# A change to a kernel

A Trainium2 kernel in raw Bass for eight cores. Each change is traced through the code before it is run; then its result is given, and at the end why.

## The inputs

From the reference program:

~~~python
kernel_name = 'mk_vit_tower_cls_d1_tok_img768_r4_4e0fca'
~~~

The reference program's inputs, by name, type and shape, before any split over the cores:

~~~text
x: float32 [64, 224, 224, 3]
cls_tok: float32 [1, 1, 192]
L0_tok_W: float32 [192, 768]
L0_tok_b: float32 [192]
L0_tok_cls_token: float32 [1, 1, 192]
L0_tok_pos_embed: float32 [1, 197, 192]
L0_attn_W_attn: float32 [192, 576]
L0_attn_b_attn: float32 [576]
L0_attn_W_proj: float32 [192, 192]
L0_attn_b_proj: float32 [192]
L0_ffn_phi: float32 [64, 16, 192]
L0_ffn_ln_g: float32 [64, 192]
L0_ffn_ln_b: float32 [64, 192]
L0_ffn_w1: float32 [64, 192, 384]
L0_ffn_b1: float32 [64, 384]
L0_ffn_w2: float32 [64, 384, 192]
L0_ffn_b2: float32 [64, 192]
~~~

## The kernel

This version passes the check below. Parts that the changes do not touch are left out, as marked.

~~~python
from contextlib import ExitStack
import concourse.bass as bass
from concourse import mybir
F32 = mybir.dt.float32
F32R = mybir.dt.float32r
ALU = mybir.AluOpType
ACT = mybir.ActivationFunctionType
AX = mybir.AxisListType
def vit_tower(
    nc: bass.Bass,
    xT_in: bass.AP,
    WT_in: bass.AP,
    pos_in: bass.AP,
    tok_in: bass.AP,
    Wqk_in: bass.AP,
    Wv_in: bass.AP,
    W_proj: bass.AP,
    b_proj: bass.AP,
    phiT_in: bass.AP,
    gT_in: bass.AP,
    bT_in: bass.AP,
    w1_in: bass.AP,
# ... lines 23 to 26 left out
):
    B, _, KC, TOK = xT_in.shape
    EMB = WT_in.shape[2]
    TT = TOK // 2
    TE = TT + TT % 2
    HEADS = 12
    HS = EMB // HEADS
    HG = 4
    GROUPS = HEADS // HG
    FC = 96
    NX = 2 * w1_in.shape[0]
    SJ = phiT_in.shape[2]
    SLOTS = 128 * SJ
    NPX = SLOTS // NX
    HID = w1_in.shape[3]
    HC = HID // 128
    CAUS = 3 * TT
    LOADED = pos_in.shape[0]
    SCALE = float(HS) ** -0.5
    FAR = 1.0e30
    EPS = 1e-5
    EPS_NORM = 1e-6
    PAIRS = NX // 2
    NW1, NW2 = 6, 5
    REST = EMB - 128
    YW = EMB + 1
    GE = NX // SJ
    assert TOK == 2 * TT and REST == 64 and GE % 2 == 0 and EMB == 2 * FC
    assert GE * NPX == 128 and B * NPX == 128 and B == 8
    ctx = ExitStack()
    with ctx:
        def sb(name, shape, dtype=F32):
            return ctx.enter_context(nc.sbuf_tensor(name, shape, dtype))
        def sbp(phase, name, shape, dtype=F32):
            return phase.enter_context(nc.sbuf_tensor(name, shape, dtype))
        def sem(name):
            return ctx.enter_context(nc.semaphore(name))
        def wait_past(eng, signal, value):
            if value > 0:
                eng.wait_ge(signal, value)
        ctx.enter_context(nc.allow_non_contiguous_dma(reason="rows of a token's features or of a patch"))
        ct_d = nc.dram_tensor("combine_scratch", (B, 128, SJ * TOK), F32, kind="Internal").ap()
        ps = ctx.enter_context(nc.psum_tensor("ps", [128, 8, 512], F32))
# ... lines 70 to 76 left out
        ew1 = [sb("ew1_0", [128, 3, HID])]
        early = [sb(f"early{u}", [128, max(KC * TOK, 3 * HID, 2 * HC * EMB)]) for u in range(3)]
        h2_all = sb("h2_all", [TT, B, 2, EMB])
        ein = [sb(f"ein{j}", [128, GE * YW]) for j in range(SJ)]
# ... lines 81 to 88 left out
        phase_a = ExitStack()
        ctx.enter_context(phase_a)
        mask = sbp(phase_a, "mask", [TT, CAUS])
        WT = early[0][:, 0:KC * EMB].rearrange("p (k e) -> p k e", k=KC)
        wqk = sbp(phase_a, "wqk", [LOADED, 2, GROUPS, 128])
        wv = sbp(phase_a, "wv", [LOADED, 2, EMB])
        wproj = sbp(phase_a, "wproj", [128, GROUPS, EMB])
        phiT = sbp(phase_a, "phiT", [FC, 2, SJ, 128])
        bproj = sbp(phase_a, "bproj", [LOADED, EMB])
# ... lines 98 to 107 left out
        st1 = sbp(phase_a, "st1", [TT, 2, 6])
        mv1 = sbp(phase_a, "mv1", [TT, 2, 2])
        ve1 = sbp(phase_a, "ve1", [TT, 2])
        rs1 = sbp(phase_a, "rs1", [TT, 2])
        xn1 = sbp(phase_a, "xn1", [LOADED, 2, EMB])
        xn1T = sbp(phase_a, "xn1T", [FC + 1, 2, TOK])
        qk_twice = sbp(phase_a, "qk_twice", [128, 2, GROUPS, TOK])
        q_high = sbp(phase_a, "q_high", [128, GROUPS, TOK], F32R)
        qT = sbp(phase_a, "qT", [128, GROUPS, TOK], F32R)
        k_high = sbp(phase_a, "k_high", [128, GROUPS, HG, TOK], F32R)
        k_rest = sbp(phase_a, "k_rest", [128, GROUPS, HG, TOK], F32R)
        vaug = sbp(phase_a, "vaug", [TT, 2, HEADS, 2 * HS])
        S = sbp(phase_a, "S", [TT, HEADS, CAUS])
        mn = sbp(phase_a, "mn", [TT, 2, HEADS])
        PT = sbp(phase_a, "PT", [TT, 3, HEADS, TT])
        den = sbp(phase_a, "den", [128, GROUPS, TOK])
        onT = sbp(phase_a, "onT", [128, GROUPS, TOK])
        st2 = sbp(phase_a, "st2", [TT, 2, 6])
        mv2 = sbp(phase_a, "mv2", [TT, 2, 2])
        ve2 = sbp(phase_a, "ve2", [TT, 2])
        rs2 = sbp(phase_a, "rs2", [TT, 2])
        xn2_all = sbp(phase_a, "xn2", [TT, 4, EMB + 1])
        def LT(i):
            return LT_all[i % 2]
        def Td(i):
            return Td_all[i % 2]
        def xn2(i):
            return xn2_all[:, 2 * (i % 2):2 * (i % 2) + 2, :]
        xn2T = sbp(phase_a, "xn2T", [FC, 2, TOK])
        slot_max = sbp(phase_a, "slot_max", [128, SJ])
        E = sbp(phase_a, "E", [TT, 2, SLOTS])
        rz = sbp(phase_a, "rz", [128, SJ])
        w1_loaded = [sem(f"w1_loaded{u}") for u in range(NW1)]
        w2_loaded = [sem(f"w2_loaded{u}") for u in range(NW2)]
        x_loaded = [sem(f"x_loaded{u}") for u in range(2)]
        WT_loaded = sem("WT_loaded")
        pos_loaded = sem("pos_loaded")
        wqk_loaded = sem("wqk_loaded")
        wv_loaded = sem("wv_loaded")
        phi_loaded = sem("phi_loaded")
        wproj_loaded = sem("wproj_loaded")
        cols_loaded = sem("cols_loaded")
        bproj_loaded = sem("bproj_loaded")
        pool_set = sem("pool_set")
        ident_set = sem("ident_set")
        mask_set = sem("mask_set")
        keys_cleared = sem("keys_cleared")
        dve_set = sem("dve_set")
        parity_ready = sem("parity_ready")
        rest_sign_ready = sem("rest_sign_ready")
        posb_ready = sem("posb_ready")
        phisq_ready = sem("phisq_ready")
        phisum_ready = sem("phisum_ready")
        phieps_ready = sem("phieps_ready")
        phirs_ready = sem("phirs_ready")
        phin_ready = sem("phin_ready")
        phisq = E[0:FC, :, :].rearrange("p c (j q) -> p c j q", j=SJ)
        posadd = xn1[:, :, :]
        def load_x(eng, i):
            eng.dma_start(xT[i % 2], xT_in[i]).then_inc(x_loaded[i % 2], 16)
        def load_w1(eng, p):
            eng.dma_start(ew1[p % NW1][:, :, :], w1_in[p]).then_inc(w1_loaded[p % NW1], 16)
        def load_w2(eng, p):
            eng.dma_start(ew2[p % NW2][:, :, :, :], w2_in[p]).then_inc(w2_loaded[p % NW2], 16)
        def setup_sp(sp):
            load_x(sp, 0)
            sp.dma_start(posb[:, :, :], pos_in).then_inc(pos_loaded, 16)
            sp.dma_start(wqk[:, :, :, :], Wqk_in).then_inc(wqk_loaded, 16)
            sp.dma_start(phiT[:, :, :, :], phiT_in).then_inc(phi_loaded, 16)
            load_x(sp, 1)
            sp.dma_start(wproj[:, :, :], W_proj).then_inc(wproj_loaded, 16)
        def setup_act(act):
            act.dma_start(WT[:, :, :], WT_in).then_inc(WT_loaded, 16)
            act.dma_start(posadd, tok_in).then_inc(pos_loaded, 16)
            act.dma_start(wv[:, :, :], Wv_in).then_inc(wv_loaded, 16)
            act.dma_start(bproj[:, :], b_proj).then_inc(bproj_loaded, 16)
            for dst, src in ((gT, gT_in), (bT, bT_in), (b1T, b1T_in)):
                act.dma_start(dst[:, :, :], src).then_inc(cols_loaded, 16)
# ... lines 186 to 191 left out
            pool.wait_ge(pool_set, 5)
            pool.affine_select(out=ident[:, :], in_=ident[:, :], compare_op=ALU.not_equal, fill=1.0,
                               base=0, pattern=[[-1, 128]], channel_multiplier=1).then_inc(ident_set, 1)
            for c in (0, 2):
                m = mask[:, c * TT:(c + 1) * TT]
                pool.affine_select(out=m, in_=m, compare_op=ALU.is_ge, fill=FAR, base=0,
                                   pattern=[[-1, TT]], channel_multiplier=1).then_inc(mask_set, 1)
            pool.memset(k_high[:, :, :, :].bitcast(F32), 0.0).then_inc(keys_cleared, 1)
            pool.memset(k_rest[:, :, :, :].bitcast(F32), 0.0).then_inc(keys_cleared, 1)
        def setup_phi_pool(pool):
            pool.wait_ge(phieps_ready, 1)
            pool.tensor_tensor(phirs[:, :, :].rearrange("f c p -> f (c p)"),
                               phisum[:, :, :].rearrange("f c p -> f (c p)"),
                               minus_half[0:FC, :], ALU.pow).then_inc(phirs_ready, 1)
        def setup_dve(dve):
            dve.memset(vaug[:, :, :, :], 1.0)
            dve.memset(xn1T[FC:FC + 1, 0, :], 1.0)
            dve.memset(xn2_all[:, :, EMB:], 1.0).then_inc(dve_set, 1)
            dve.wait_ge(ident_set, 1)
            dve.tensor_reduce(parity[:, :], ident[:, :].rearrange("p (s u r) -> p s u r", s=4, u=2)[:, :, 1, :],
                              AX.XY, ALU.add).then_inc(parity_ready, 1)
            dve.wait_ge(parity_ready, 1)
            dve.tensor_scalar(rest_sign[:, :], parity[:, :], -2.0, 1.0, ALU.mult, ALU.add).then_inc(rest_sign_ready, 1)
            dve.wait_ge(pos_loaded, 32)
            dve.tensor_tensor(posb[0:TT, :, :], posb[0:TT, :, :], posadd[0:TT, :, :], ALU.add).then_inc(posb_ready, 1)
        def setup_norms_act(act):
            act.wait_ge(phi_loaded, 16)
            for c in range(2):
                act.activation(phisq[:, c, :, :], phiT[:, c, :, :], ACT.Square).then_inc(phisq_ready, 1)
        def setup_norms_dve(dve):
            dve.wait_ge(phisq_ready, 2)
            for c in range(2):
                dve.tensor_reduce(phisum[:, c, :], phisq[:, c, :, :].rearrange("f j (p n) -> f p j n", p=NPX),
                                  AX.XY, ALU.add).then_inc(phisum_ready, 1)
            dve.wait_ge(phisum_ready, 2)
            dve.tensor_scalar(phisum[:, :, :], phisum[:, :, :], EPS_NORM, None, ALU.add).then_inc(phieps_ready, 1)
        def setup_phi_dve(dve):
            dve.wait_ge(phirs_ready, 1)
            for c in range(2):
                v_ = phiT[:, c, :, :].rearrange("f j (p n) -> f j p n", p=NPX)
                dve.tensor_tensor(v_, v_, phirs[:, c, :].unsqueeze(1).unsqueeze(3).broadcast_to([FC, SJ, NPX, GE]),
                                  ALU.mult).then_inc(phin_ready, 1)
        Z_ready = sem("Z_ready")
        h_ready = sem("h_ready")
# ... lines 236 to 245 left out
        q_high_ready = sem("q_high_ready")
        q_split = sem("q_split")
        k_high_ready = sem("k_high_ready")
        k_split = sem("k_split")
        k_split_pool = sem("k_split_pool")
        v_ready = sem("v_ready")
        v_copied = sem("v_copied")
        S_ready = sem("S_ready")
        S_masked = sem("S_masked")
        mn_ready = sem("mn_ready")
        P_ready = sem("P_ready")
        PT_ready = sem("PT_ready")
        PT_copied = sem("PT_copied")
        O_ready = sem("O_ready")
        rden_ready = sem("rden_ready")
        den_moved = sem("den_moved")
        onT_ready = sem("onT_ready")
        proj_ready = sem("proj_ready")
        h2_ready = sem("h2_ready")
        st2_ready = sem("st2_ready")
        mv2_ready = sem("mv2_ready")
        ve2_ready = sem("ve2_ready")
        rs2_ready = sem("rs2_ready")
        xn2_ready = sem("xn2_ready")
        xn2T_ready = sem("xn2T_ready")
        xn2T_copied = sem("xn2T_copied")
        LT_ready = sem("LT_ready")
        LT_copied = sem("LT_copied")
        smax_ready = sem("smax_ready")
        tpart_ready = sem("tpart_ready")
        tpartT_ready = sem("tpartT_ready")
# ... lines 277 to 286 left out
        CT_stored = [sem(f"CT_stored{u}") for u in range(2)]
        Xs_ready = sem("Xs_ready")
        rz_ready = sem("rz_ready")
        xs_ready = sem("xs_ready")
        ein_loaded = [sem(f"ein_loaded{j}") for j in range(SJ)]
        smax_last_ready = sem("smax_last_ready")
        Td_last_ready = sem("Td_last_ready")
        TdT_last_ready = sem("TdT_last_ready")
        E_last_ready = sem("E_last_ready")
        LAST = B - 1
        LAST_TURN_BANK = (5, 0, 1, 2)
        def seg(bank, width=TOK):
            return ps[:, bank, 0:2 * width].rearrange("p (c t) -> p c t", c=2)
        def head_keys(dst, g):
            return dst[32 * g:32 * (g + 1), :, g, :]
        SUM_ROWS = [HS + r % HS for r in range(2 * HS)]
        def weigh_bank(i, j):
            return 3 if j < 2 else 0 if i == LAST else 4
        def keep_busy(pe, bank, times):
            for _ in range(times):
                pe.matmul(ps[:, bank, 0:128], ident[:, :], ident[:, :], start=True, stop=True)
        class pe_att:
            @staticmethod
            def embed(pe, i, t):
                if t == 0:
                    if i == 0:
                        pe.wait_ge(WT_loaded, 16)
                    if i == 1:
                        pe.wait_ge(h_ready, 1)
                    pe.wait_ge(x_loaded[i % 2], (i // 2 + 1) * 16)
                    wait_past(pe, h2_ready, i - 1)
                for k in range(KC):
                    mm = pe.matmul(ps[0:TT, 3, t * EMB:(t + 1) * EMB], xT[i % 2][:, k, t * TT:(t + 1) * TT],
                                   WT[:, k, :], start=(k == 0), stop=(k == KC - 1))
                if t == 1:
                    mm.then_inc(Z_ready, 1)
            @staticmethod
            def turn(pe, i, src, bank, ready, done):
                if i == 0:
                    pe.wait_ge(ident_set, 1)
                pe.wait_ge(ready, i + 1)
                for t in range(2):
                    for c in range(2):
                        mm = pe.transpose(ps[0:FC, bank, c * TOK + t * TT:c * TOK + (t + 1) * TT],
                                          src[0:TT, t, c * FC:(c + 1) * FC], ident[0:TT, 0:TT])
                mm.then_inc(done, 1)
            @staticmethod
            def qk(pe, i, j):
                if j == 0:
                    if i == 0:
                        pe.wait_ge(wqk_loaded, 16)
                    pe.wait_ge(xn1T_copied, i + 1)
                    wait_past(pe, PT_copied, i * GROUPS)
                for c in range(2):
                    n = FC + 1 - c
                    mm = pe.matmul(ps[:, j, 0:TOK], wqk[0:n, c, j, :], xn1T[0:n, c, :], start=(c == 0), stop=(c == 1))
                mm.then_inc(qk_ready, 1)
            @staticmethod
            def v(pe, i):
                if i == 0:
                    pe.wait_ge(wv_loaded, 16)
                for t in range(2):
                    for c in range(2):
                        n = FC + 1 - c
                        mm = pe.matmul(ps[0:TT, 4, t * EMB:(t + 1) * EMB], xn1T[0:n, c, t * TT:(t + 1) * TT],
                                       wv[0:n, c, :], start=(c == 0), stop=(c == 1))
                mm.then_inc(v_ready, 1)
            @staticmethod
            def scores(pe, i, j):
# ... lines 356 to 359 left out
                else:
                    pe.wait_ge(S_masked, (i * GROUPS + j) * 2)
                for k, keys in enumerate((k_high, k_rest)):
                    pe.matmul(ps[0:TT, 0, 0:HG * TE], qT[:, j, 0:TT], keys[:, j, :, 0:TE],
                              start=(k == 0), stop=(k == 1))
                for k, keys in enumerate((k_high, k_rest)):
                    for g in range(0, HG, 2):
                        mm = pe.matmul(ps[0:TT, 1 + g // 2, :].rearrange("p (g t) -> p g t", g=2)[:, :, 0:TOK],
# ... lines 368 to 370 left out
            def probs_turn(pe, i, j):
                pe.wait_ge(P_ready, i * GROUPS + j + 1)
                if j == 0:
                    pe.wait_ge(S_masked, (i + 1) * GROUPS * 2)
                else:
                    pe.wait_ge(PT_copied, i * GROUPS + j)
                for c in range(3):
                    for g in range(HG):
                        mm = pe.transpose(ps[0:TT, c, g * TT:(g + 1) * TT],
                                          S[:, HG * j + g, c * TT:(c + 1) * TT], ident[0:TT, 0:TT])
                mm.then_inc(PT_ready, 1)
            @staticmethod
            def weigh(pe, i, part, embedded):
                pe.wait_ge(PT_copied, i * GROUPS + 2 + part)
                pe.wait_ge(v_copied, i + 1)
                if part == 0:
                    pe.wait_ge(h_ready, embedded)
                    wait_past(pe, h2_ready, i)
                elif i < LAST:
                    wait_past(pe, E_ready, 2 * i - 1)
                for j in ((0, 1), (2,))[part]:
                    o = ps[:, weigh_bank(i, j), (j % 2) * TOK:(j % 2 + 1) * TOK].rearrange("p (c t) -> p c t", c=2)
                    for g in range(HG):
                        pe.matmul(o[32 * g:32 * (g + 1)], vaug[:, 0, HG * j + g, :], PT[:, 0:2, HG * j + g, :],
                                  start=True, stop=False)
                    for g in range(HG):
                        mm = pe.matmul(o[32 * g:32 * (g + 1), 1, :], vaug[:, 1, HG * j + g, :], PT[:, 2, HG * j + g, :],
                                       start=False, stop=True)
                mm.then_inc(O_ready, 1)
            @staticmethod
            def proj(pe, i):
                if i == 0:
                    pe.wait_ge(wproj_loaded, 16)
                pe.wait_ge(onT_ready, 2 * (i + 1))
                for t in range(2):
                    for j in range(GROUPS):
                        mm = pe.matmul(ps[0:TT, 3, t * EMB:(t + 1) * EMB], onT[:, j, t * TT:(t + 1) * TT],
                                       wproj[:, j, :], start=(j == 0), stop=(j == GROUPS - 1))
                mm.then_inc(proj_ready, 1)
        class act_att:
            @staticmethod
            def turn(act, i, dst, bank, ready, done):
                act.wait_ge(ready, i + 1)
                act.activation(dst[0:FC, :, :], ps[0:FC, bank, 0:2 * TOK].rearrange("p (c t) -> p c t", c=2),
                               ACT.Copy).then_inc(done, 1)
            @staticmethod
            def qk(act, i):
                if i == 0:
                    act.wait_ge(keys_cleared, 1)
                    act.wait_ge(rest_sign_ready, 1)
                act.wait_ge(qk_spread, i + 1)
                wait_past(act, S_ready, i * GROUPS)
                act.activation(q_high[:, :, :], qk_twice[:, 0, :, :], ACT.Copy, scale=rest_sign[:, 0:1]
                               ).then_inc(q_high_ready, 1)
                for g in range(HG):
                    act.activation(head_keys(k_high, g), qk_twice[32 * g:32 * (g + 1), 1, :, :],
                                   ACT.Copy).then_inc(k_high_ready, 1)
            @staticmethod
            def v(act, i):
                act.wait_ge(v_ready, i + 1)
                if i == 0:
                    act.wait_ge(dve_set, 1)
                wait_past(act, O_ready, 2 * i)
                act.activation(vaug[:, :, :, 0:HS],
                               ps[0:TT, 4, 0:2 * EMB].rearrange("p (t n r) -> p t n r", t=2, r=HS),
                               ACT.Copy).then_inc(v_copied, 1)
            @staticmethod
            def probs(act, i, j):
                act.wait_ge(mn_ready, i * GROUPS + j + 1)
                for n in range(HG * j, HG * (j + 1)):
                    for t in range(2):
                        s = S[:, n, t * TT:(2 * t + 1) * TT]
                        p = act.activation(s, s, ACT.Exp, bias=mn[:, t, n:n + 1], scale=-1.0)
                p.then_inc(P_ready, 1)
            @staticmethod
            def probs_turn(act, i, j):
                act.wait_ge(PT_ready, i * GROUPS + j + 1)
                if j == 0:
                    wait_past(act, O_ready, 2 * i)
                act.activation(PT[:, :, HG * j:HG * (j + 1), :].rearrange("p c g t -> p c (g t)"),
                               ps[0:TT, 0:3, 0:HG * TT],
                               ACT.Copy).then_inc(PT_copied, 1)
        def layernorm_stats(dve, i, src, st, mv, src_ready, st_ready, mv_ready):
            dve.wait_ge(src_ready, i + 1)
            for t in range(2):
                s_ = dve.bn_stats(st[:, t, :], src[:, t, :])
            s_.then_inc(st_ready, 1)
            dve.wait_ge(st_ready, i + 1)
            dve.memset(spare[:, :], 0.0)
            for t in range(2):
                s_ = dve.bn_aggr(mv[:, t, :], st[:, t, :])
            s_.then_inc(mv_ready, 1)
        class dve_att:
            @staticmethod
            def embed(dve, i):
                dve.wait_ge(Z_ready, i + 1)
                wait_past(dve, hb_ready, i)
                if i == 0:
                    dve.wait_ge(posb_ready, 1)
                dve.tensor_tensor(h[:, :, :], ps[0:TT, 3, 0:2 * EMB].rearrange("p (t e) -> p t e", t=2),
                                  posb[0:TT, :, :], ALU.add).then_inc(h_ready, 1)
                layernorm_stats(dve, i, h, st1, mv1, h_ready, st1_ready, mv1_ready)
            @staticmethod
            def norm1(dve, i):
                dve.wait_ge(rs1_ready, i + 1)
                wait_past(dve, xn1T_ready, i)
                for t in range(2):
                    s_ = dve.tensor_scalar(xn1[0:TT, t, :], h[:, t, :], mv1[:, t, 0:1], rs1[:, t:t + 1],
                                           ALU.subtract, ALU.mult)
                s_.then_inc(xn1_ready, 1)
            @staticmethod
            def spread(dve, i, part):
                first, second = ([u * HS + r % HS for r in range(2 * HS)] for u in range(2))
                if part == 0:
                    dve.wait_ge(qk_ready, i * GROUPS + 2)
                    for j, rows_ in ((0, first), (1, second)):
                        dve.stream_shuffle(qk_twice[:, :, j, :], ps[:, 0:2, 0:TOK], rows_)
                else:
                    dve.wait_ge(qk_ready, i * GROUPS + 3)
                    for qk, rows_ in ((0, first), (1, second)):
                        m = dve.stream_shuffle(qk_twice[:, qk, 2, :], ps[:, 2, 0:TOK], rows_)
                    m.then_inc(qk_spread, 1)
            @staticmethod
            def k(dve, i):
                wait_past(dve, S_ready, i * GROUPS)
                if i == 0:
                    dve.wait_ge(keys_cleared, 2)
# ... lines 498 to 504 left out
                dve.scalar_tensor_tensor(out=qT[:, :, :], in0=qk_twice[:, 0, :, :], scalar=parity[:, 0:1],
                                         in1=q_high[:, :, :], op0=ALU.mult, op1=ALU.add).then_inc(q_split, 1)
            @staticmethod
            def softmax(dve, i, j):
                n = i * GROUPS + j + 1
                s = S[:, HG * j:HG * (j + 1), :]
                dve.wait_ge(S_ready, n)
                if n == 1:
                    dve.wait_ge(mask_set, 2)
                wait_past(dve, PT_ready, i * GROUPS)
                dve.scalar_tensor_tensor(out=s[:, :, 0:TT],
                                         in0=ps[0:TT, 0, 0:HG * TE].rearrange("p (g t) -> p g t", g=HG)[:, :, 0:TT],
                                         scalar=-SCALE, in1=mask[:, 0:TT].unsqueeze(1).broadcast_to([TT, HG, TT]),
                                         op0=ALU.mult, op1=ALU.add).then_inc(S_masked, 1)
                dve.scalar_tensor_tensor(out=s[:, :, TT:],
                                         in0=ps[0:TT, 1:3, :].rearrange("p b (g t) -> p (b g) t", g=2)[:, :, 0:TOK],
                                         scalar=-SCALE, in1=mask[:, TT:].unsqueeze(1).broadcast_to([TT, HG, TOK]),
                                         op0=ALU.mult, op1=ALU.add).then_inc(S_masked, 1)
                dve.wait_ge(S_masked, 2 * n)
                for t in range(2):
                    m = dve.tensor_reduce(mn[:, t, HG * j:HG * (j + 1)], s[:, :, t * TT:(2 * t + 1) * TT], AX.X,
                                          ALU.min)
                m.then_inc(mn_ready, 1)
            @staticmethod
            def weigh(dve, i, part):
                js = (slice(0, 2), slice(2, 3))[part]
                n = 2 * i + part + 1
                o = ps[:, weigh_bank(i, 2 * part), 0:(js.stop - js.start) * TOK].rearrange("p (j t) -> p j t", t=TOK)
                dve.wait_ge(O_ready, n)
                dve.stream_shuffle(den[:, js, :], o, SUM_ROWS).then_inc(den_moved, 1)
                dve.wait_ge(den_moved, n)
                dve.reciprocal(den[:, js, :], den[:, js, :]).then_inc(rden_ready, 1)
                dve.wait_ge(rden_ready, n)
                wait_past(dve, proj_ready, i)
                dve.tensor_tensor(onT[:, js, :], o, den[:, js, :], ALU.mult).then_inc(onT_ready, 1)
            @staticmethod
            def resid(dve, i):
                dve.wait_ge(proj_ready, i + 1)
                dve.wait_ge(hb_ready, i + 1)
                dve.tensor_tensor(h2_all[:, i, :, :], ps[0:TT, 3, 0:2 * EMB].rearrange("p (t e) -> p t e", t=2),
                                  hb[:, :, :], ALU.add).then_inc(h2_ready, 1)
                layernorm_stats(dve, i, h2_all[:, i, :, :], st2, mv2, h2_ready, st2_ready, mv2_ready)
            @staticmethod
            def norm2(dve, i):
                dve.wait_ge(rs2_ready, i + 1)
                wait_past(dve, Xs_ready, (i - 1) * 4)
                for t in range(2):
                    s_ = dve.tensor_scalar(xn2(i)[:, t, 0:EMB], h2_all[:, i, t, :], mv2[:, t, 0:1], rs2[:, t:t + 1],
                                           ALU.subtract, ALU.mult)
                s_.then_inc(xn2_ready, 1)
        def pool_heads(i):
            return 1 if i == 0 else 3
        def pool_heads_through(i):
            return 1 + 3 * i
        def pool_k(pool, i):
            wait_past(pool, S_ready, i * GROUPS)
            pool.wait_ge(qk_spread, i + 1)
            for g in range(pool_heads(i)):
                pool.wait_ge(k_high_ready, i * HG + g + 1)
                pool.tensor_tensor(head_keys(k_rest, g), qk_twice[32 * g:32 * (g + 1), 1, :, :],
                                   head_keys(k_high, g), ALU.subtract).then_inc(k_split_pool, 1)
                pool.wait_ge(k_split_pool, pool_heads_through(i) - pool_heads(i) + g + 1)
        def pool_rstd(pool, i, mv, ve, rs, mv_ready, ve_ready, rs_ready, reader):
            pool.wait_ge(mv_ready, i + 1)
            pool.tensor_tensor(ve[:, :], mv[:, :, 1], eps_ln[0:TT, 0:2], ALU.add).then_inc(ve_ready, 1)
            pool.wait_ge(ve_ready, i + 1)
            wait_past(pool, reader, i)
            pool.tensor_tensor(rs[:, :], ve[:, :], minus_half[0:TT, 0:2], ALU.pow).then_inc(rs_ready, 1)
        def logits_bank(i, k):
            return k if i == B - 1 else (6, 7, 5, 4)[k]
        def tokmax_bank(i):
            return 7 if i == B - 1 else 4 if i == B - 2 else 5
# ... lines 577 to 593 left out
            def tokmax_turn(pe, i):
                pe.wait_ge(tpart_ready, i + 1)
                for t in range(2):
                    mm = pe.transpose(ps[0:TT, tokmax_bank(i), t * 128:(t + 1) * 128], tok_part[:, t * TT:(t + 1) * TT],
                                      ident[:, :])
                mm.then_inc(tpartT_ready, 1)
            @staticmethod
            def tokmax_spread(pe, i):
                pe.wait_ge(tdiag_ready, i + 1)
                for t in range(2):
                    mm = pe.matmul(ps[:, tokmax_bank(i), 256 + t * TT:256 + (t + 1) * TT], ones[:, :], tok_diag[:, t, :],
                                   start=True, stop=True)
                mm.then_inc(tbc_ready, 1)
            @staticmethod
            def shifted_turn(pe, i, embedded):
                pe.wait_ge(Td_first_ready, i + 1)
                pe.wait_ge(Td_ready, 2 * (i + 1))
                pe.wait_ge(LT_copied, (i + 1) * 4)
                pe.wait_ge(xn1T_copied, embedded)
                for t in range(2):
                    for j in range(SJ):
                        mm = pe.transpose(ps[0:TT, 4 + 2 * t + j // 4, (j % 4) * 128:(j % 4 + 1) * 128],
                                          Td(i)[:, j, t * TT:(t + 1) * TT], ident[:, :])
                    mm.then_inc(TdT_ready, 1)
            @staticmethod
            def last_turn(pe, k):
                pe.wait_ge(Td_last_ready, k + 1)
                for t in range(2):
                    for u in range(2):
                        mm = pe.transpose(ps[0:TT, LAST_TURN_BANK[k], (2 * t + u) * 128:(2 * t + u + 1) * 128],
                                          Td(LAST)[:, 2 * k + u, t * TT:(t + 1) * TT], ident[:, :])
                mm.then_inc(TdT_last_ready, 1)
# ... lines 626 to 641 left out
            def logits(act, i, k):
                act.wait_ge(LT_ready, i * 4 + k + 1)
                if k == 0:
                    wait_past(act, U_ready, i - 1)
                    wait_past(act, tpart_ready, i - 1)
                act.activation(LT(i)[:, 2 * k:2 * k + 2, :], seg(logits_bank(i, k)), ACT.Copy).then_inc(LT_copied, 1)
            @staticmethod
            def spread(act, i):
                act.wait_ge(tbc_ready, i + 1)
                wait_past(act, U_ready, i)
                act.activation(tok_bc[:, :], ps[:, tokmax_bank(i), 256:256 + TOK], ACT.Copy).then_inc(tbc_copied, 1)
            @staticmethod
            def combine(act, i):
                act.wait_ge(U_ready, i + 1)
                act.activation(Td(i)[:, :, :], Td(i)[:, :, :], ACT.Exp).then_inc(CT_ready, 1)
            @staticmethod
            def dispatch(act, i):
                wait_past(act, Xs_ready, i * 4)
                for t in range(2):
                    act.wait_ge(TdT_ready, 2 * i + t + 1)
                    act.activation(E[:, t, :], ps[0:TT, 4 + 2 * t:6 + 2 * t, :].rearrange("p k n -> p (k n)"),
                                   ACT.Exp).then_inc(E_ready, 1)
            @staticmethod
            def last_dispatch(act, k):
                act.wait_ge(TdT_last_ready, k + 1)
                act.wait_ge(Xs_ready, LAST * 4)
                act.activation(E[:, :, 2 * k * 128:2 * (k + 1) * 128],
                               ps[0:TT, LAST_TURN_BANK[k], :].rearrange("p (t n) -> p t n", t=2),
                               ACT.Exp).then_inc(E_last_ready, 1)
            @staticmethod
            def rows(act, i, k):
                act.wait_ge(rz_ready, i * 4 + k + 1)
                o = seg(6 + k % 2, EMB + 1)
                for u in range(2):
                    j = 2 * k + u
                    wait_past(act, ein_loaded[j], i * 16)
                    x_ = act.activation(xs[:, j, :], o[:, u, 0:EMB], ACT.Copy, scale=rz[:, j:j + 1])
                x_.then_inc(xs_ready, 1)
        SLOT_PARTS = (slice(0, SJ // 2), slice(SJ // 2, 3 * SJ // 4), slice(3 * SJ // 4, SJ))
        class dve_moe:
            @staticmethod
            def slotmax(dve, i, part):
                js = SLOT_PARTS[part]
                dve.wait_ge(LT_copied, i * 4 + 2 + part)
                dve.tensor_reduce(slot_max[:, js], LT(i)[:, js, :], AX.X, ALU.max).then_inc(smax_ready, 1)
            @staticmethod
            def shift(dve, i, part):
                js = SLOT_PARTS[part]
                dve.wait_ge(smax_ready, 3 * i + part + 1)
                wait_past(dve, TdT_ready, 2 * (i - 1))
                wait_past(dve, CT_stored[i % 2], i // 2 * 16)
                dve.tensor_tensor(Td(i)[:, js, :], LT(i)[:, js, :],
                                  slot_max[:, js].unsqueeze(2).broadcast_to([128, js.stop - js.start, TOK]),
                                  ALU.subtract).then_inc(Td_ready, 1)
            @staticmethod
            def last_shift(dve, k):
                js = slice(2 * k, 2 * k + 2)
                dve.wait_ge(LT_copied, LAST * 4 + k + 1)
                dve.tensor_reduce(slot_max[:, js], LT(LAST)[:, js, :], AX.X, ALU.max).then_inc(smax_last_ready, 1)
                dve.wait_ge(smax_last_ready, k + 1)
                if k == 0:
                    dve.wait_ge(CT_stored[LAST % 2], LAST // 2 * 16)
                dve.tensor_tensor(Td(LAST)[:, js, :], LT(LAST)[:, js, :],
                                  slot_max[:, js].unsqueeze(2).broadcast_to([128, 2, TOK]),
                                  ALU.subtract).then_inc(Td_last_ready, 1)
            @staticmethod
            def tokpart(dve, i):
                wait_past(dve, tpartT_ready, i)
                dve.tensor_reduce(tok_part[:, :], LT(i)[:, :, :].rearrange("p j t -> p t j"), AX.X,
                                  ALU.max).then_inc(tpart_ready, 1)
            @staticmethod
            def tokmax(dve, i):
                dve.wait_ge(tpartT_ready, i + 1)
                dve.tensor_reduce(tok_max[:, :], ps[0:TT, tokmax_bank(i), 0:256].rearrange("p (t n) -> p t n", t=2), AX.X,
                                  ALU.max).then_inc(tmax_ready, 1)
                dve.wait_ge(tmax_ready, i + 1)
                for t in range(2):
                    d = dve.tensor_scalar(tok_diag[:, t, :], ident[0:TT, 0:TT], tok_max[:, t:t + 1], None,
                                          ALU.mult)
                d.then_inc(tdiag_ready, 1)
            @staticmethod
            def dispatch(dve, i, k):
                n = i * 4 + k + 1
                dve.wait_ge(Xs_ready, n)
                dve.reciprocal(rz[:, 2 * k:2 * k + 2], seg(6 + k % 2, EMB + 1)[:, :, EMB]).then_inc(rz_ready, 1)
        PE_ORDER = ["a.s0", "n.spread", "n.x3", "e.embed0", "a.s1", "e.embed1", "m.turn2", "a.s2", "m.l0", "a.p0",
                    "m.l1", "a.p1", "m.l2", "m.l3", "a.p2", "e.turn1", "a.w0", "m.dturn", "e.q0", "e.q1", "e.q2",
                    "a.w1", "m.x0", "m.x1", "a.proj", "m.tokmax", "e.v", "m.x2"]
        ACT_ORDER = ["n.spread", "a.s0", "n.x3", "m.turn2", "m.before", "a.s1", "m.l0", "a.p0", "a.s2", "m.l1",
                     "a.p1", "m.l2", "m.l3", "e.turn1", "a.p2", "m.dturn", "e.qk", "m.x0", "m.x1", "e.v", "m.x2"]
        DVE_ORDER = ["a.s0", "n.x3", "m.norm2", "a.s1", "a.s2", "e.embed", "e.norm1", "m.slot0", "m.slot1",
                     "m.shift1", "m.slot2", "m.shift2", "a.weigh0", "e.spread0", "e.spread1", "a.weigh1", "m.x0",
                     "m.x1", "m.tokpart", "e.k", "m.tokmax", "a.proj", "m.x2"]
        PE_LAST = ["a.s0", "n.spread", "n.x3", "a.s1", "m.turn2", "a.s2", "m.l0", "a.p0", "m.l1", "a.p1", "m.l2",
# ... lines 736 to 738 left out
        ACT_LAST = ["n.spread", "a.s0", "n.x3", "m.turn2", "m.before", "a.s1", "m.l0", "a.p0", "a.s2", "m.l1", "a.p1",
                    "m.l2", "m.l3", "a.p2", "m.dturn", "m.x0", "m.x1", "m.x2", "z.turn2", "m.x3", "z.l0", "z.l1",
                    "z.d0", "z.l2", "z.x0", "z.d1", "m.spread", "z.l3", "z.x1", "z.d2", "z.d3", "z.x2", "z.x3"]
        DVE_LAST = ["a.s0", "n.x3", "m.norm2", "a.s1", "a.s2", "m.slot0", "m.slot1", "m.shift1", "m.slot2",
# ... lines 743 to 875 left out
        def pool_combine(pool, i):
            pool.wait_ge(tbc_copied, i + 1)
            pool.wait_ge(LT_copied, (i + 1) * 4)
            if i == LAST:
                pool.wait_ge(TdT_last_ready, 4)
            else:
                pool.wait_ge(TdT_ready, 2 * (i + 1))
            pool.tensor_tensor(Td(i)[:, :, :], LT(i)[:, :, :],
                               tok_bc[:, :].unsqueeze(1).broadcast_to([128, SJ, TOK]),
                               ALU.subtract).then_inc(U_ready, 1)
        def pool_shift(pool, i):
            js = SLOT_PARTS[0]
            pool.wait_ge(smax_ready, 3 * i + 1)
            wait_past(pool, TdT_ready, 2 * (i - 1))
            wait_past(pool, CT_stored[i % 2], i // 2 * 16)
            pool.tensor_tensor(Td(i)[:, js, :], LT(i)[:, js, :],
                               slot_max[:, js].unsqueeze(2).broadcast_to([128, js.stop - js.start, TOK]),
                               ALU.subtract).then_inc(Td_first_ready, 1)
# ... lines 894 to 913 left out
        def move_xs(sp, i, k):
            sp.wait_ge(xs_ready, i * 4 + k + 1)
            for j in (2 * k, 2 * k + 1):
                sp.dma_start(ein[j][i:128:B, 0:GE * EMB], xs[:, j, :]
                             ).then_inc(ein_loaded[j], 16)
        def store_combine(sp, i):
            sp.wait_ge(CT_ready, i + 1)
            sp.dma_start(ct_d[i], Td(i)[:, :, :].rearrange("p j t -> p (j t)")).then_inc(CT_stored[i % 2], 16)
        def all_turns(eng, run, last=(), setup_phi=None):
            run(eng, -1, "e")
            if setup_phi is not None:
                setup_phi(eng)
            run(eng, 0, "ae")
            for i in range(1, B - 1):
                run(eng, i, "aem")
            run(eng, B - 1, "am", *last)
        phase_a.close()
        NT = 3
        NY = 2
        STAT_LEAD = 14
        BATCHES = [range(0, 2), range(2, GE)] + [range(j * GE, (j + 1) * GE) for j in range(1, SJ)]
# ... lines 935 to 944 left out
        STORED = B - 2
# ... lines 946 to 969 left out
        def turn_bank(p):
            return p % 2
        def hidden_bank(p, u):
            return 2 + 2 * (p % 2) + u
        def out_bank(p):
            return 6 + p % 2
        def rows(n):
            return ein[n // GE][:, n % GE * EMB:(n % GE + 1) * EMB]
        def store_outputs(sp, p):
            sp.wait_ge(Y_copied, p + 1)
            if 2 * p % GE == 0:
                sp.wait_ge(ones_set, 2 * p // GE + 1)
            for u in range(2):
                n = 2 * p + u
                sp.dma_start(cys[n // GE][n % GE:128:GE, :, 0:EMB], ys[p % NY][:, u, :]).then_inc(ys_moved[p % NY], 16)
        class pe_expert:
            @staticmethod
            def turn(pe, p):
                pe.wait_ge(ehn_ready, 2 * (p + 1))
                wait_past(pe, ehT_ready, p - 1)
                e = 2 * p % GE
                for c in range(3):
                    mm = pe.transpose(ps[:, turn_bank(p), c * 128:(c + 1) * 128],
                                      ein[2 * p // GE][:, e * EMB + c * 128:e * EMB + (c + 1) * 128], ident[:, :])
                mm.then_inc(eh_turned, 1)
# ... lines 995 to 1029 left out
            def hidden(act, p):
                act.wait_ge(H_ready, p + 1)
                wait_past(act, Y_ready, p - 1)
                for u in range(2):
                    for m in range(HC):
                        g = act.activation(hid[p % 2][:, u, m, :], ps[:, hidden_bank(p, u), m * 128:(m + 1) * 128],
                                           ACT.Gelu, bias=b1T[:, m, 2 * p + u:2 * p + u + 1])
                g.then_inc(hid_ready, 1)
        class dve_expert:
            @staticmethod
            def stats(dve, n):
                if n % GE == 0:
                    dve.wait_ge(ein_loaded[n // GE], B * 16)
                dve.bn_stats(est[:, n, :], rows(n)).then_inc(est_ready, 1)
            @staticmethod
            def moments(dve, g):
                dve.wait_ge(est_ready, BATCHES[g].stop)
                dve.memset(spare[:, :], 0.0)
                for n in BATCHES[g]:
                    s_ = dve.bn_aggr(emv[:, n, :], est[:, n, :])
                s_.then_inc(emv_ready, 1)
            @staticmethod
            def norm(dve, n):
                dve.wait_ge(ers_ready, next(g for g, ns in enumerate(BATCHES) if n in ns) + 1)
                dve.tensor_scalar(rows(n), rows(n), emv[:, n, 0:1], ers[:, n:n + 1], ALU.subtract,
                                  ALU.mult).then_inc(ehn_ready, 1)
            @staticmethod
            def turned(dve, p):
                if p == 0:
                    dve.wait_ge(cols_loaded, 3 * 16)
                dve.wait_ge(eh_turned, p + 1)
                wait_past(dve, H_ready, p - NT + 1)
                for c in range(3):
                    e = dve.tensor_scalar(ehT[p % NT][:, c, :], ps[:, turn_bank(p), c * 128:(c + 1) * 128],
                                          gT[:, c, p:p + 1], bT[:, c, p:p + 1], ALU.mult, ALU.add)
                e.then_inc(ehT_ready, 1)
            @staticmethod
            def outputs(dve, p):
                dve.wait_ge(Y_ready, p + 1)
                wait_past(dve, ys_moved[p % NY], p // NY * 32)
                dve.tensor_copy(ys[p % NY][:, :, :].rearrange("q u e -> q (u e)"),
                                ps[:, out_bank(p), 0:2 * EMB]).then_inc(Y_copied, 1)
            @staticmethod
            def ones_column(dve, j):
                dve.memset(cys[j][:, :, EMB:YW], 1.0).then_inc(ones_set, 1)
            @staticmethod
            def bias(dve, j):
                for u in range(NY):
                    dve.wait_ge(ys_moved[u], (j + 1) * (GE // 2 // NY) * 32)
                if j == 0:
                    dve.wait_ge(b2_loaded, 16)
                dve.tensor_tensor(cys[j][:, :, 0:EMB], cys[j][:, :, 0:EMB],
                                  b2q[:, j, :].unsqueeze(1).broadcast_to([128, B, EMB]), ALU.add).then_inc(biased, 1)
        def pool_rstd_rows(pool, g):
            ns = slice(BATCHES[g].start, BATCHES[g].stop)
            pool.wait_ge(emv_ready, g + 1)
            pool.tensor_tensor(eve[:, ns], emv[:, ns, 1], eps_ln[:, 0:len(BATCHES[g])], ALU.add).then_inc(eve_ready, 1)
            pool.wait_ge(eve_ready, g + 1)
            pool.tensor_tensor(ers[:, ns], eve[:, ns], minus_half[:, 0:len(BATCHES[g])], ALU.pow).then_inc(ers_ready, 1)
        def combine_pe(pe, i, js):
            for t in range(2):
                for j in js:
                    if t == 0:
                        pe.wait_ge(biased, j + 1)
                    mm = pe.matmul(ps[0:TT, combine_bank(i) + t, 0:YW], CT_all[i][:, j, t * TT:(t + 1) * TT],
                                   cys[j][:, i, :], start=(j == 0), stop=(j == SJ - 1))
            if js.stop == SJ:
                mm.then_inc(comb_ready, 1)
        def combine_bank(i):
            return 2 * (i % 4)
        def combine_dve(dve, i):
            o = ps[0:TT, combine_bank(i):combine_bank(i) + 2, :]
            dve.wait_ge(comb_ready, i + 1)
            dve.reciprocal(crd[:, i, :], o[:, :, EMB]).then_inc(crd_ready, 1)
            dve.wait_ge(crd_ready, i + 1)
            for t in range(2):
                r_ = dve.scalar_tensor_tensor(out=h2_all[:, i, t, :], in0=o[:, t, 0:EMB], scalar=crd[:, i, t:t + 1],
                                              in1=h2_all[:, i, t, :], op0=ALU.mult, op1=ALU.add)
            r_.then_inc(out_ready, 1)
# ... lines 1109 to 1195 left out
            def _(act):
                setup_act(act)
                all_turns(act, run_act, [ACT_LAST])
                act.wait_ge(ident_set, 1)
                act.wait_ge(cols_loaded, 3 * 16)
                act.activation(gelu_first[:, :], ident[:, 0:1], ACT.Gelu)
                for p in range(PAIRS):
                    act_expert.hidden(act, p)
                    if p == 3:
                        act_moe.spread(act, LAST)
                for i in range(STORED, B):
                    act_moe.combine(act, i)
# ... lines 1208 to 1256 left out
            def _(pool):
                setup_pool(pool)
                all_turns(pool, run_pool, setup_phi=setup_phi_pool)
                pool_rstd_rows(pool, 0)
                pool_rstd_rows(pool, 1)
                pool_combine(pool, LAST - 1)
                pool_rstd_rows(pool, 2)
                pool_combine(pool, LAST)
                for g in range(3, len(BATCHES)):
                    pool_rstd_rows(pool, g)
CORES = 8
PATCH = 16
HALF = 96
ROWS = 128
LOADED = 112
def lay_out(inputs):
# ... lines 1273 to 1286 left out
    half = (side * side + 2) // 2
    def columns(a, part):
        a = np.asarray(a)
        return a.T.reshape(a.shape[1] // part, part, a.shape[0]).transpose(1, 0, 2)
    wa = np.asarray(inputs['L0_attn_W_attn'])
    by_head = np.arange(2 * emb).reshape(2, 3, 4, emb // 12)
    blocks = np.stack([by_head[0, 0:2], by_head[1, 0:2], by_head[:, 2]]).transpose(0, 2, 1, 3).reshape(-1)
    def with_bias(w, bias):
        first = np.asarray(bias).reshape(1, 1, -1)
        return in_full(np.concatenate([w, np.concatenate([first, np.zeros_like(first)], axis=1)], axis=0))
    def in_full(a):
        return np.pad(a, [(0, LOADED - a.shape[0])] + [(0, 0)] * (a.ndim - 1))
    pos = np.pad(np.asarray(inputs['L0_tok_pos_embed'])[0], ((1, 0), (0, 0)))
    tok = np.concatenate([np.asarray(inputs['cls_tok'])[0], np.asarray(inputs['L0_tok_cls_token'])[0],
                          np.tile(np.asarray(inputs['L0_tok_b'])[None, :], (side * side, 1))], axis=0)
# ... lines 1302 to 1306 left out
    shared = {
# ... lines 1308 to 1313 left out
        'b_proj': in_full(np.tile(np.asarray(inputs['L0_attn_b_proj'])[None, :], (half, 1))),
# ... lines 1315 to 1322 left out
        'b2': np.tile(np.asarray(inputs['L0_ffn_b2']).reshape(groups, per_group, emb).transpose(1, 0, 2), (npx, 1, 1)),
# ... lines 1324 to 1327 left out
def kernel(**inputs):
# ... lines 1329 to 1336 left out
    args = [nc.dram_tensor("in_xT", xs[0].shape, F32, kind="ExternalInput").ap()]
    for name, a in shared.items():
        args.append(nc.dram_tensor(f"in_{name}", a.shape, F32, kind="ExternalInput").ap())
    args.append(nc.dram_tensor("out", (images, tokens, emb), F32, kind="ExternalOutput").ap())
# ... lines 1341 to 1345 left out
~~~

## The check

Each version is built for the chip and then run in the instruction-level simulator with its race detector on. The run must end, and the outputs must be finite and agree with the reference within bounds. A version can fail by a data race, a semaphore race, a deadlock, NaN or inf, wrong values, a read of memory that it has not written, or a refusal by the build. The simulator fills memory that was never written with NaN and refuses most reads of bytes that still belong to an earlier tile. The race detector takes semaphore waits and drains, with what follows from them, as order. Queue order serves between TensorE's matmuls and transposes, except in the row-tile case below; on another engine it does not order a compute instruction's write after an earlier compute instruction's read, whatever the distance. It also counts as data races, when nothing orders them, two engines on one PSUM bank and 32-partition quadrant, reads included; two matmuls from different row tiles of one tiling mode into one bank and quadrant; and two Pool instructions in which different Q7 cores both read or both write the same 16 partitions, the cores being counted from each operand's start partition. A wait on an engine's compute instruction covers its earlier compute instructions. Most reads of SBUF or PSUM bytes last written under another tensor's name are refused, padding included.

## Change 1, to the kernel above

~~~diff
--- before.py
+++ after.py
@@ -51,6 +51,7 @@
     REST = EMB - 128
     YW = EMB + 1
     GE = NX // SJ
+    DEN_BLOCKS = (-(-2 * TOK // 32), -(-TOK // 32))
     assert TOK == 2 * TT and REST == 64 and GE % 2 == 0 and EMB == 2 * FC
     assert GE * NPX == 128 and B * NPX == 128 and B == 8
     ctx = ExitStack()
@@ -120,7 +121,9 @@
         S = sbp(phase_a, "S", [TT, HEADS, CAUS])
         mn = sbp(phase_a, "mn", [TT, 2, HEADS])
         PT = sbp(phase_a, "PT", [TT, 3, HEADS, TT])
-        den = sbp(phase_a, "den", [128, GROUPS, TOK])
+        den = [sbp(phase_a, f"den{part}", [128, blocks, 32]) for part, blocks in enumerate(DEN_BLOCKS)]
+        rden = [sbp(phase_a, f"rden{part}", [128, blocks, 32]) for part, blocks in enumerate(DEN_BLOCKS)]
+        rcol = [sbp(phase_a, f"rcol{part}", [128, blocks]) for part, blocks in enumerate(DEN_BLOCKS)]
         onT = sbp(phase_a, "onT", [128, GROUPS, TOK])
         st2 = sbp(phase_a, "st2", [TT, 2, 6])
         mv2 = sbp(phase_a, "mv2", [TT, 2, 2])
@@ -204,6 +207,7 @@
                                phisum[:, :, :].rearrange("f c p -> f (c p)"),
                                minus_half[0:FC, :], ALU.pow).then_inc(phirs_ready, 1)
         def setup_dve(dve):
+            dve.memset(ps[:, 0:5, 192:512], 1.0)
             dve.memset(vaug[:, :, :, :], 1.0)
             dve.memset(xn1T[FC:FC + 1, 0, :], 1.0)
             dve.memset(xn2_all[:, :, EMB:], 1.0).then_inc(dve_set, 1)
@@ -258,6 +262,7 @@
         PT_copied = sem("PT_copied")
         O_ready = sem("O_ready")
         rden_ready = sem("rden_ready")
+        rcol_ready = sem("rcol_ready")
         den_moved = sem("den_moved")
         onT_ready = sem("onT_ready")
         proj_ready = sem("proj_ready")
@@ -299,7 +304,6 @@
             return ps[:, bank, 0:2 * width].rearrange("p (c t) -> p c t", c=2)
         def head_keys(dst, g):
             return dst[32 * g:32 * (g + 1), :, g, :]
-        SUM_ROWS = [HS + r % HS for r in range(2 * HS)]
         def weigh_bank(i, j):
             return 3 if j < 2 else 0 if i == LAST else 4
         def keep_busy(pe, bank, times):
@@ -529,14 +533,20 @@
             def weigh(dve, i, part):
                 js = (slice(0, 2), slice(2, 3))[part]
                 n = 2 * i + part + 1
-                o = ps[:, weigh_bank(i, 2 * part), 0:(js.stop - js.start) * TOK].rearrange("p (j t) -> p j t", t=TOK)
+                bank, blocks, width = weigh_bank(i, 2 * part), DEN_BLOCKS[part], (js.stop - js.start) * TOK
                 dve.wait_ge(O_ready, n)
-                dve.stream_shuffle(den[:, js, :], o, SUM_ROWS).then_inc(den_moved, 1)
+                dve.transpose(den[part][:, :, :].rearrange("p b c -> p (b c)"), ps[:, bank, 0:32 * blocks]
+                              ).then_inc(den_moved, 1)
                 dve.wait_ge(den_moved, n)
-                dve.reciprocal(den[:, js, :], den[:, js, :]).then_inc(rden_ready, 1)
+                dve.reciprocal(rcol[part][:, :], den[part][:, :, HS]).then_inc(rcol_ready, 1)
+                dve.wait_ge(rcol_ready, n)
+                dve.transpose(rden[part][:, :, :], rcol[part][:, :].unsqueeze(2).broadcast_to([128, blocks, 32])
+                              ).then_inc(rden_ready, 1)
                 dve.wait_ge(rden_ready, n)
                 wait_past(dve, proj_ready, i)
-                dve.tensor_tensor(onT[:, js, :], o, den[:, js, :], ALU.mult).then_inc(onT_ready, 1)
+                dve.tensor_tensor(onT[:, js, :].rearrange("p j t -> p (j t)"), ps[:, bank, 0:width],
+                                  rden[part][:, :, :].rearrange("p b c -> p (b c)")[:, 0:width],
+                                  ALU.mult).then_inc(onT_ready, 1)
             @staticmethod
             def resid(dve, i):
                 dve.wait_ge(proj_ready, i + 1)
~~~

### Trace

1. The diff, hunk by hunk.
 - `DEN_BLOCKS`: the counts of 32-column blocks, ceil(2·TOK/32) and ceil(TOK/32).
 - `den` becomes two tensors `den0`, `den1` [128, blocks, 32]; `rden0`, `rden1` of the same shapes and `rcol0`, `rcol1` [128, blocks] are added in phase_a.
 - `setup_dve` gains a first instruction, `dve.memset(ps[:, 0:5, 192:512], 1.0)`: all 128 partitions, PSUM banks 0 to 4, columns 192 to 511.
 - Semaphore `rcol_ready` is added; `SUM_ROWS` is removed.
 - `dve_att.weigh` changes from shuffle, reciprocal, multiply to transpose, reciprocal of one column per block, broadcast transpose, multiply. It touches banks 3, 4 and, for the last image, 0.

2. Sizes. EMB = 2·96 = 192, HS = 16, HG = 4, GROUPS = 3, B = 8. TOK is `side*side+2`, and side is not printed. The form `TE = TT + TT % 2` and LOADED = 112 fit side 14: TOK = 198, TT = 99. As a worked example that gives 2·TOK = 396 and 13 blocks (416 columns), then 7 blocks (224 columns). Growth in space: the old `den` was 3·198·4 = 2376 bytes per partition; the new set is 2·20·128 + 80 = 5200 bytes. The growth is about 2.8 KB and the total cannot be formed from the printed lines.

3. Does the new arithmetic put the right reciprocal at each place? In quadrant g, the weigh matmuls give rows 32g+0..15 as the weighted values and rows 32g+16..31 as the sums, because `vaug` columns HS and above hold 1.0. The Vector transpose works on 32×32 blocks, as the Trainium skill's VectorE page says. So den[32g+c, b, r] = o[32g+r, 32b+c]. Taking r = HS = 16 gives rcol[32g+c, b] = 1/sum at column 32b+c. The second transpose takes input [32g+c, b, any] and gives rden[32g+r, b, c] = rcol[32g+c, b], which is the reciprocal for column 32b+c in every row r. Flattened and cut to `width`, it lines up with ps[:, bank, 0:width]. The values are right.

4. Who writes the padding columns? Part 0 reads bank 3, columns 396..415. Embed and proj write bank 3 at 0..383 on rows 0:TT, and weigh writes 0..395 on 128 rows. Columns 396..415 therefore come only from the new memset, which covers 192..511. Part 1 for i < 7 reads bank 4 to column 223: `v` writes 0..383 on rows 0:TT, and the rest is the memset's 1.0. For i = 7 it is bank 0 to column 223, also inside the memset, with later writes there. Padding results land beyond `width` and are dropped. A poor value there reaches only its own column of the block, since a transpose and a per-element reciprocal do not mix columns. The reciprocal does read padding: stale scores in bank 0 might in principle be 0 in row 32g+16. Bank 0 at those columns holds the probabilities turned last, on rows 0:TT. Row 16, columns 198..223 falls in head 2 of `g * TT`, where column 198+q is query q and row 16 is key 16. A causally masked probability there is exactly 0 for q < 16 in chunk 0. Does an inf then appear?

5. Continuing that question: for i = 7 the `probs_turn` of group 2 writes bank 0, columns 0..395, rows 0..98, with transposed probabilities. At row 16, columns 198..213 the entries would be queries 0..15 against key 16, masked with FAR, so exp gives 0. The reciprocal of 0 gives inf in rcol1 at padding positions (block 6, partitions c = 6..21 of quadrant 0). Whether a later PE_LAST step overwrites bank 0 before a.w1 is not settled here: embed does not run, and logits use bank k = 0 in the last image (`logits_bank` returns k), with z steps possibly later or m.l0 earlier. PE_LAST is partly left out. An inf on the way in a padding position is possible at the last image. It would be a late event.

6. Ordering of the reused scratch within DVE. den[part] is read by the reciprocal that increments `rcol_ready`, and the wait `rcol_ready, n` follows. rcol is read by the transpose, and `rden_ready, n` follows. rden is read by the multiply that increments `onT_ready`; `proj` waits `onT_ready >= 2(i+1)`, and `resid` waits `proj_ready >= i+1` before image i+1's weigh. n runs 1, 2, ..., 16, one increment each: i = 0 gives 1 and 2, i = 3 gives 7 and 8, i = 7 gives 15 and 16. Every wait is met by exactly its own increment, so neither a hang nor a semaphore race comes from these.

7. Operand rules. The first transpose has one PSUM input, float32, and an SBUF output. The second has one SBUF input with a zero step. The multiply has one PSUM tensor input and one SBUF input, within the limit of one PSUM tensor input per Vector instruction. The memset writes 4-byte elements to PSUM, which is legal. Nothing here is refused on the stated rules.

8. The memset's neighbours across engines. It is the first DVE instruction, with no wait and no increment of its own. `dve_set` is incremented by the third later memset, which covers it. Who waits on `dve_set` in the printed code? Only `act_att.v`, at i == 0. PE's first writes to bank 3 come from `pe_att.embed` at i = 0, t = 0: `pe.wait_ge(WT_loaded, 16)`, `pe.wait_ge(x_loaded[0], 16)`, and `wait_past(pe, h2_ready, -1)`, which is no wait. Then `pe.matmul(ps[0:TT, 3, t * EMB:(t + 1) * EMB], ...)`.

9. Can those waits imply the memset? WT_loaded comes from the ACT queue's `act.dma_start(WT...)`, the first of `setup_act`, with no wait before it. x_loaded[0] comes from `load_x(sp, 0)`, the first of `setup_sp`, also with no wait. Neither passes through DVE. If warm-up `keep_busy` runs first it needs `ident`, set by Pool after `pool_set`; `ident_set` is incremented by Pool's affine_select. Its printed wait is `pool_set, 5`, again no DVE term. The body that opens the PE block is left out, so an unseen wait on `dve_set` there cannot be excluded; no printed line of the old version needs one before embed.

10. What overlaps? The memset writes bank 3, columns 192..511, on all four quadrants. Embed t = 1 writes bank 3, columns 192..383, rows 0:TT: the same bytes. Embed t = 0 writes columns 0..191 of the same bank and quadrants, so it is a bank conflict as well. The Trainium skill's PSUM page says a TensorE write and a VectorE write in one bank and quadrant collide, disjoint columns included. The DMA latency makes the memset probably finish first in time, but no semaphore says so, and the race check counts order only.

11. Other banks. Banks 0 and 1 (`qk`) follow `xn1T_copied`, which rests on DVE's h_ready and later waits; those cover DVE's earlier memset. Banks 2 and 4 follow in the same way. Bank 3 by embed 0 stands open. DVE's own embed at i = 0 waits `Z_ready`, which orders DVE after PE, not PE after the memset.

12. Weighing. The new block arithmetic, its semaphores and its scratch reuse hold up. The unordered pair of DVE's bank 3 memset and PE's first embed matmuls is present on every schedule and is met at the very start. The possible inf in padding at image 7 comes far later. Forecast: a data race on PSUM bank 3, with the remaining doubt being an unseen wait at the head of the PE block.

Verdict before the run: it fails with a data race (chance of passing: 6 in 100).

### Result

The version failed with a data race.

~~~text
PsumBankConflict: PSUM bank conflict (core 0): PE WRITE(ps) and the earlier DVE WRITE(ps) both use PSUM bank 3, partitions 0-31, and nothing orders them: the earlier instruction is DVE instruction #1 and engine PE is only synchronized with DVE instructions through #0.
Prior Instruction I-4235 : DVE Memset out=[dt.float32@ps_set+192:[[4096, 128], [512, 5], [1, 320]]] mode=Const constant=1065353216 
[cut]
~~~

## Trying a fix

Steps 8 to 10 found it. DVE instruction #1 is the new memset, and PE, synchronized with DVE only through #0, writes bank 3 in the first embed. A `dve_set` wait there covers all five banks for every later PE write.

~~~diff
--- before.py
+++ after.py
@@ -316,4 +316,5 @@
                     if i == 0:
                         pe.wait_ge(WT_loaded, 16)
+                        pe.wait_ge(dve_set, 1)
                     if i == 1:
                         pe.wait_ge(h_ready, 1)
~~~

`dve_set` rises once, on a later DVE memset with no printed wait before it, so PE's wait covers the PSUM memset and closes no cycle. No space is added. Left risks are a PE warm-up ahead of embed in left-out lines, and the reciprocal of exact zeros in padding, such as bank 0 at image 7. Those infs stay beyond `width`, so they should not reach the outputs. A pass is likely. Chance of passing: 82 in 100.

The patched version produced NaN or inf.

~~~text
NonfiniteError: rcol1 has 32 nonfinite elements, 0.11160714285714285%
~~~

### A second try, on top of the first

The first try's cause held: the bank 3 conflict is gone, and a fault it hid shows. The second transpose reads `rcol1` as [128, 7, 32], 28672 elements; 32 of them are 0.1116 percent, one value broadcast 32 times. Part 1 is 198 wide but turns 224 columns, so columns 198 to 223 are padding. The memset fills them once. From image 1 on, `shifted_turn` likely leaves shifted logits in bank 4 there, and a slot's maximum minus itself is exactly 0; its reciprocal is inf. At image 7 bank 0 holds masked zeros likewise (step 5). The repair must keep the reciprocal's input off zero. Every true sum holds exp(0), near 1, so a floor of 0.5 alters only padding. It serves both parts and all banks, without another PSUM write.

~~~diff
--- before.py
+++ after.py
@@ -540,6 +540,8 @@
                               ).then_inc(den_moved, 1)
                 dve.wait_ge(den_moved, n)
-                dve.reciprocal(rcol[part][:, :], den[part][:, :, HS]).then_inc(rcol_ready, 1)
-                dve.wait_ge(rcol_ready, n)
+                dve.tensor_scalar(rcol[part][:, :], den[part][:, :, HS], 0.5, None, ALU.max).then_inc(rcol_ready, 1)
+                dve.wait_ge(rcol_ready, 2 * n - 1)
+                dve.reciprocal(rcol[part][:, :], rcol[part][:, :]).then_inc(rcol_ready, 1)
+                dve.wait_ge(rcol_ready, 2 * n)
                 dve.transpose(rden[part][:, :, :], rcol[part][:, :].unsqueeze(2).broadcast_to([128, blocks, 32])
                               ).then_inc(rden_ready, 1)
~~~

Padding is finite, so the floor makes every reciprocal finite and at most 2. `rcol_ready` rises twice per weighing, to 2n - 1 and 2n, ending at 32 for n = 16. The earlier transpose's read of `rcol` is covered by `rden_ready`. No space is added. The remaining risk is another fault in left-out lines, such as an unordered use of the padding columns; true sums stay above 0.5. Chance of passing: 87 in 100.

The patched version passed the check.

The run confirms that the order on `dve_set` and the floor of 0.5 together suffice; the patched version was not run on a chip. It cures both faults. The first embed now also waits for the memsets of `vaug`, `xn1T` and `xn2_all`, and each weighing gains an instruction and a wait. That shifted logits supply the zero is inferred: `PE_ORDER` puts "m.dturn" before "a.w1", and for images 1 to 6 part 1 of `weigh` waits on `E_ready`, but the lines that run these orders are left out and no run names the writer. That bank 0 "holds masked zeros likewise" at image 7 also rests on the left-out part of `PE_LAST`. The floor answers the check's demand for finite values: the transposes and per-element steps keep each padding column apart and the multiply stops at `width`, so by the printed lines the infs did not reach the outputs.

## Why change 1 failed

The rule comes from the Trainium skill's PSUM page: two engines on one bank and quadrant need an order, whichever columns they use. Before the change, the printed DVE code touched bank 3 only after `Z_ready`, so PE's first embed needed no wait on DVE.

The second rule is the check's: a float32 value that is dropped later must still be finite where a Vector instruction reads it. The old shuffle and reciprocal covered only the columns of the tokens, where each sum holds an exp(0). Whole blocks of 32 take in padding as well, and a memset done once does not hold it at 1.0 after PE reuses the bank.

On a chip the lines leave a real hazard: a collision raises an error and can drop the Vector write. The input DMAs take time, so an actual overlap is only possible, not run.

The trace in hindsight. The forecast was right, by the right cause. Steps 8 to 10 decided it. The result settles the doubt about an unseen PE wait. Step 4 is false where it says bank 4 holds `v` "and the rest is the memset's 1.0": `logits_bank` gives `(6, 7, 5, 4)` and `shifted_turn` writes banks 4 to 7, so later images leave other data there. Step 2's 198 tokens was a guess from unprinted `side`, but the count in the second message fits its 7 blocks. Steps 4 and 5 left a zero in padding open, and step 5 placed it at the last image. The first try's run bore out a nonfinite reciprocal in `rcol1`, though it does not name the image. Its count is one value broadcast 32 times, while step 5's zeros would give at least 16 such values, so the run most likely stopped on a different zero, before image 7. The first try was right that such an inf stays beyond `width`, but the check refuses it all the same. The patched version floors the value with `ALU.max` before the reciprocal.

To carry over. When a setup write to PSUM is added on one engine, check every other engine's first access to each covered bank and quadrant for a wait that leads back to that write; waits on input DMAs that were issued with no wait before them do not supply it. When an operation is widened to whole blocks, check what later writers leave in the padding, and whether a reciprocal of it stays finite.
